# A change to a kernel

A Trainium2 kernel in raw Bass. Each change is traced through the code before it is run; then its result is given, and at the end why.

## The inputs

From the reference program:

~~~python
kernel_name = 'mk_gnn_resnorm_d1_gnn_r16_6e1e0a'
~~~

The reference program's inputs, by name, type and shape:

~~~text
x: float32 [3125, 128]
src: int32 [103125]
dst: int32 [103125]
L0_gnn_Wq1: float32 [128, 512]
L0_gnn_bq1: float32 [512]
L0_gnn_Wk1: float32 [128, 512]
L0_gnn_bk1: float32 [512]
L0_gnn_Wv1: float32 [128, 512]
L0_gnn_bv1: float32 [512]
L0_gnn_Ws1: float32 [128, 512]
L0_gnn_bs1: float32 [512]
L0_gnn_Wq2: float32 [512, 256]
L0_gnn_bq2: float32 [256]
L0_gnn_Wk2: float32 [512, 256]
L0_gnn_bk2: float32 [256]
L0_gnn_Wv2: float32 [512, 256]
L0_gnn_bv2: float32 [256]
L0_gnn_Ws2: float32 [512, 128]
L0_gnn_bs2: float32 [128]
~~~

## The kernel

This version passes the check below. Parts that the changes do not touch are left out, as marked.

~~~python
from contextlib import ExitStack
import concourse.bass as bass
import concourse.mybir as mybir
F32 = mybir.dt.float32
F16 = mybir.dt.float16
BF16 = mybir.dt.bfloat16
I32 = mybir.dt.int32
ALU = mybir.AluOpType
ACT = mybir.ActivationFunctionType
AX = mybir.AxisListType
RMAX = bass.bass_isa.ReduceOp.max
N = 3125
TP = 125
NT = N // TP
C = 128
H1, H2 = 4, 2
E = 103125
CE = 125
NCH = E // CE
CG = 11
CP = NCH // CG
PT = 4
PW = PT * TP
PIECES = [(a, min(a + PW, N)) for a in range(0, N, PW)]
NP = len(PIECES)
EXP_PARTS = ((0, 1), (2, 3), (4, 5, 6))
LEAD = 5
ROW_SPLIT = ((0, 112), (112, TP))
SA = 5
SB = N // SA
NB = 2
WR = NB * TP
WD = WR // SA
NW = -(-N // (2 * WD)) * 2
HB = -(-SB // 2)
KF = 15
KF0, KF1 = 9, 5
ROWS_BY_ACT = (4, 9, 11, 13)
RING = 5
PAD = -1.0
BIG = 2.0 ** 100
SCALE = float(C) ** -0.5
TINY = 1e-30
NO_EDGE = 1e28
P_UP = 2.0 ** 14
V_UP = 2.0 ** 12
EXPONENT = 0x7F800000
INVERSE = 254 << 23
EPS_DENOM = 1e-16
EPS_NORM = 1e-5
def blocks_of(k):
    return [v for v, has in enumerate((k < KF0, k >= KF1)) if has]
def wait(eng, sem, value):
    if not (isinstance(value, int) and value <= 0):
        eng.wait_ge(sem, value)
def tiles_of(p):
    return range(PIECES[p][0] // TP, PIECES[p][1] // TP)
def build(nc, x, src, dst, Wq1, bq1, Wk1, bk1, Wv1, bv1, Ws1, bs1,
          Wq2, bq2, Wk2, bk2, Wv2, bv2, Ws2, bs2, out):
    mask_dram = nc.dram_tensor("mask_scratch", (NW * WD, N), F32, kind="Internal").ap()
    hT_dram = nc.dram_tensor("hT_scratch", (NT, C, H1 * TP), F32, kind="Internal").ap()
    with ExitStack() as ctx:
        def sb(name, shape, dt=F32):
            return ctx.enter_context(nc.sbuf_tensor(name, shape, dt))
        ident = sb("ident", [C, C])
        h_max = sb("h_max", [C, H1, NT, 1])
        xres = sb("xres", [TP, NT, C])
        with ExitStack() as lay:
            def sb1(name, shape, dt=F32):
                return lay.enter_context(nc.sbuf_tensor(name, shape, dt))
            layer1 = {
                "featT": sb1("xT", [C, NT, 1, TP]),
                "KT": sb1("KT1", [C, H1, 2, N], F16),
                "V": sb1("V1", [TP, NT, H1, 2, C], F16),
                "v_back": sb1("v_back1", [C, H1 * C]),
                "Wq": sb1("Wq1_sb", [C, 1, H1 * C]),
                "Ws": sb1("Ws1_sb", [C, 1, H1 * C]),
                "bq": sb1("bq1_sb", [C, H1]),
                "bs": sb1("bs1_sb", [TP, H1 * C]),
            }
            mask_and_projections(nc, x, src, dst, Wk1, bk1, Wv1, bv1, Wq1, bq1, Ws1, bs1, bs2,
                                 ident, xres, layer1, mask_dram)
            attention(nc, 1, H1, 1, layer1, mask_dram, ident, hT_dram=hT_dram, h_max=h_max)
        with ExitStack() as lay:
            def sb2(name, shape, dt=F32):
                return lay.enter_context(nc.sbuf_tensor(name, shape, dt))
            layer2 = {
                "featT": sb2("hT", [C, NT, H1, TP]),
                "KT": sb2("KT2", [C, H2, 2, N], F16),
                "V": sb2("V2", [TP, NT, H2, 2, C], F16),
                "v_back": sb2("v_back2", [C, H2 * C]),
                "Wq": sb2("Wq2_sb", [C, H1, H2 * C]),
                "Ws": sb2("Ws2_sb", [C, H1, C]),
                "bq": sb2("bq2_sb", [C, H2]),
            }
            y = sb2("y", [TP, NT, C])
            stats = sb2("stats", [TP, NT, 6])
            projections2(nc, Wk2, bk2, Wv2, bv2, Wq2, bq2, Ws2, layer2, hT_dram, h_max, ident)
            attention(nc, 2, H2, H1, layer2, mask_dram, ident, xres=xres, y=y, stats=stats)
            layer_norm(nc, y, stats, out)
class Scales:
    def __init__(self, nc, sb, sem, layer, H, KC, W, v_row, bias_cols, v_back, abs_w, up, bank, ident):
        self.nc, self.H, self.KC, self.W = nc, H, KC, W
        self.v_row, self.cols = v_row, bias_cols
        self.v_back, self.abs_w, self.bank, self.ident = v_back, abs_w, bank, ident
        self.top = sb(f"feature_max{layer}", [C, KC])
        self.top_b = sb(f"feature_max_b{layer}", [C, KC, C])
        self.abs_rows = sb(f"bias_rows{layer}", [C, 3, H * C])
        self.up = up
        names = ("abs_weights", "feature_bounds", "bounds_summed", "ratio", "root", "scales", "scale_columns", "scaled")
        (self.s_abs, self.s_top, self.s_bound, self.s_ratio, self.s_root, self.s_up, self.s_colp, self.s_scaled) = (
            sem(f"{n}_ready{layer}") for n in names)
    def magnitudes(self, act):
        for i in range(3):
            act.activation(self.abs_w[:, i, :, :], self.W[i][:, :, :], ACT.Abs).then_inc(self.s_abs, 1)
            act.activation(self.abs_rows[:, i, :], self.v_row[:, :] if i == 2 else self.abs_rows[:, i, :], ACT.Abs).then_inc(self.s_abs, 1)
    def root(self, act):
        act.wait_ge(self.s_ratio, 1)
        act.activation(self.up[:, 0, :], self.up[:, 0, :], ACT.Sqrt).then_inc(self.s_root, 1)
    def bounds(self, pe):
        pe.wait_ge(self.s_abs, 6)
        pe.wait_ge(self.s_top, 1)
        for i in range(3):
            for k in range(self.KC):
                last = pe.matmul(self.bank[i][:, 0:self.H * C], self.top_b[:, k, :], self.abs_w[:, i, k, :],
                                 start=k == 0, stop=k == self.KC - 1)
            last.then_inc(self.s_bound, 1)
    def columns(self, pe):
        pe.wait_ge(self.s_up, 1)
        for i in range(2):
            for h in range(self.H):
                n = i * self.H + h
                last = pe.matmul(self.bank[4][:, n:n + 1], self.up[0:1, i, h * C:(h + 1) * C], self.ident[0:1, 0:1],
                                 start=True, stop=True)
        last.then_inc(self.s_colp, 1)
    def largest(self, dve, link, features):
        link(dve.tensor_reduce(self.top[:, :], features, AX.XY, ALU.max, apply_absolute_value=True))
        dve.tensor_copy(self.top_b[:, :, :], self.top[:, :].unsqueeze(2).broadcast_to([C, self.KC, C])
                        ).then_inc(self.s_top, 1)
    def scale(self, dve, link):
        up, bound, H = self.up, self.abs_rows, self.H
        def power(to, of):
            link(dve.tensor_scalar(to.bitcast(I32), of.bitcast(I32), EXPONENT, None, ALU.bitwise_and))
        def inverse(to, of, sem=None):
            link(dve.tensor_scalar(to.bitcast(I32), of.bitcast(I32), -1, INVERSE, ALU.mult, ALU.add), sem)
        for i in range(3):
            dve.wait_ge(self.s_bound, i + 1)
            ins = dve.scalar_tensor_tensor(bound[:, i, :], self.bank[i][:, 0:H * C], TINY, bound[:, i, :], ALU.max, ALU.add)
        link(ins)
        power(up[:, 0, :], bound[:, 0, :])
        inverse(up[:, 0, :], up[:, 0, :])
        dve.tensor_tensor(up[:, 0, :], bound[:, 1, :], up[:, 0, :], ALU.mult).then_inc(self.s_ratio, 1)
        power(self.v_back[:, :], bound[:, 2, :])
        inverse(up[:, 2, :], self.v_back[:, :])
        dve.tensor_scalar(self.v_back[:, :], self.v_back[:, :], 1.0 / (V_UP * P_UP), None, ALU.mult)
        link(dve.tensor_scalar(up[:, 2, :], up[:, 2, :], V_UP, None, ALU.mult))
        dve.wait_ge(self.s_root, 1)
        power(up[:, 0, :], up[:, 0, :])
        inverse(up[:, 1, :], up[:, 0, :], self.s_up)
        for i in (0, 2, 1):
            w = self.W[i]
            factor = up[:, i, :].unsqueeze(1).broadcast_to([C, self.KC, H * C])
            dve.tensor_tensor(w[:, :, :], w[:, :, :], factor, ALU.mult).then_inc(self.s_scaled, 1)
        dve.tensor_tensor(self.v_row[:, :], self.v_row[:, :], up[:, 2, :], ALU.mult).then_inc(self.s_scaled, 1)
        dve.wait_ge(self.s_colp, 1)
        for i in range(2):
            b = self.cols[i]
            dve.tensor_tensor(b[:, :], b[:, :], self.bank[4][:, i * H:(i + 1) * H], ALU.mult).then_inc(self.s_scaled, 1)
        self.wait_scaled(dve)
    def wait_weights(self, eng):
        eng.wait_ge(self.s_scaled, 2)
    def wait_scaled(self, eng):
        eng.wait_ge(self.s_scaled, 6)
def mask_and_projections(nc, x, src, dst, Wk, bk, Wv, bv, Wq, bq, Ws, bs, bs2,
                         ident, xres, L, mask_dram):
    xT, KT, V = L["featT"], L["KT"], L["V"]
    with ExitStack() as ctx:
        def sb(name, shape, dt=F32):
            return ctx.enter_context(nc.sbuf_tensor(name, shape, dt))
        def sem(name):
            return ctx.enter_context(nc.semaphore(name))
        Wk_sb, Wv_sb = sb("Wk1_sb", [C, 1, H1 * C]), sb("Wv1_sb", [C, 1, H1 * C])
        bk_sb, bv_sb = sb("bk1_sb", [C, H1]), sb("bv1_sb", [C, H1 * C])
        work = sb("work", [C, 5 * 512])
        abs_w = work[:, 0:3 * H1 * C].rearrange("c (i k n) -> c i k n", i=3, k=1)
        k_now = work[:, 3 * H1 * C:].rearrange("c (i n) -> c i n", i=2)
        v_now = sb("v_now", [TP, 2, H1, C])
        bs2_sb = sb("bs2_sb", [TP, C])
        ends_i = sb("ends_i", [CP, 2, CG * CE], I32)
        ends_f = ends_i[:, :, :].bitcast(F32)
        digit = sb("digit", [CE, NCH])
        at_least = v_now[:, :, :, :].rearrange("p i h c -> p (i h c)")[:, 0:NCH]
        row_of, col_of = sb("row_of", [CE, NCH + KF]), sb("col_of", [CE, NCH + KF])
        dstE, srcE = row_of[:, 0:NCH], col_of[:, 0:NCH]
        rows, cols = sb("rows", [CE, WR], F16), sb("cols", [CE, 2 * HB], F16)
        base = sb("base", [CE, NW])
        hot = sb("hot", [C, RING * (WR + 2 * HB)], BF16)
        row_hot = hot[0:CE, 0:RING * WR].rearrange("e (r n) -> e r n", r=RING)
        col_hot = hot[0:CE, RING * WR:].rearrange("e (r n) -> e r n", r=RING)
        up = hot[:, 0:2 * 3 * H1 * C].bitcast(F32).rearrange("c (i n) -> c i n", i=3)
        zeros = sb("zeros", [1, HB], BF16)
        tiny, big = sb("tiny", [TP, 1]), sb("big", [TP, 1])
        none, log = (work[0:TP, n * NB * 2 * HB:(n + 1) * NB * 2 * HB].rearrange("p (v b) -> p v b", v=NB) for n in range(2))
        win = sb("win", [CP, NW, CG])
        chunk_id = sb("chunk_id", [CP, CG])
        dmin, dmax = sb("dmin", [CP, CG]), sb("dmax", [CP, CG])
        below, touch = (sb(n, [CP, NW, CG]) for n in ("below", "touch"))
        span, span_all = sb("span", [CP, 4, NW]), sb("span_all", [CP, 4, NW])
        excess = sb("excess", [1, 3, NW])
        minus_rel, row_diff = sb("minus_rel", [CE, 2, KF]), sb("row_diff", [CE, 3, WR], BF16)
        one = sb("one", [CE, 1])
        first_c, steps_f, ends_cum, zero_row = (sb(n, [1, NW]) for n in ("first_c", "steps_f", "ends_cum", "zero_row"))
        end_c = sb("end_c", [1, NW])
        steps_i = sb("steps_i", [1, NW], I32)
        starts_f, offs_f = sb("starts_f", [1, NW]), sb("offs_f", [1, NW])
        table = sb("table", [1, 3, NW], I32)
        first_i = sb("first_i", [1, NW], I32)
        most, few = sb("most", [1, 1]), sb("few", [1, 1], I32)
        banks = ctx.enter_context(nc.psum_tensor("mask_banks", [C, 8, 512], F32))
        bank = [banks[:, i, :] for i in range(5)]
        def counts(u, v):
            i = 2 * NB * u + 2 * v
            return banks[0:TP, i:i + 2, 0:HB]
        s_ends = [sem("dst_loaded"), sem("src_loaded")]
        s_x, s_wk, s_bias, s_late = (sem(n) for n in ("x_loaded", "weights_loaded", "bias_loaded", "late_loaded"))
        s_ident0, s_ident, s_const = sem("ident_zeroed"), sem("ident_ready"), sem("const_ready")
        s_dve = sem("dve_chain")
        s_xtp, s_xt = sem("xT_in_psum"), sem("xT_ready")
        s_kp, s_k = sem("key_in_psum"), sem("key_ready")
        s_vp, s_v = sem("value_in_psum"), sem("value_ready")
        s_ep, s_e = sem("ends_in_psum"), sem("ends_ready")
        s_span, s_all = sem("span_ready"), sem("span_reduced")
        s_table = sem("table_ready")
        s_hot, s_hot_free = sem("hot_ready"), sem("hot_free")
        s_rel, s_diff, s_row_act = sem("relative_rows_ready"), sem("row_difference_ready"), sem("rows_by_act_ready")
        s_cnt = sem("count_in_psum")
        s_none, s_log, s_masked = sem("none_ready"), sem("logarithm_ready"), sem("mask_ready")
        s_stored = [sem("mask_stored_even"), sem("mask_stored_odd")]
# ... lines 239 to 243 left out
        def rows_cut(k):
            return slice(blocks_of(k)[0] * TP, (blocks_of(k)[-1] + 1) * TP)
        def ends_in(eng, which, dram):
            eng.dma_start(ends_i[:, which, :], dram.rearrange("(p n) -> p n", p=CP)).then_inc(s_ends[which], 16)
        XG = 4
        x_groups = [range(a, min(a + XG, NT)) for a in range(0, NT, XG)]
        EG = 6
        e_groups = [(w, g, min(g + EG, CG)) for w in range(2) for g in range(0, CG, EG)]
        KB, VB, EB = (0, 1), (2, 3), (0, 1)
        with nc.Block() as block:
# ... lines 254 to 268 left out
            def _(act):
# ... lines 270 to 301 left out
                def evacuate(w, u, step):
                    v = step // 2
                    if step == 0:
                        act.wait_ge(s_cnt, w + 1)
                    if step % 2 == 0:
                        wait(act, s_stored[v], 16 * len(ROW_SPLIT) * w)
                        act.activation(log[:, v, :].rearrange("p (a b) -> p a b", a=2), counts(u, v), ACT.Ln,
                                       bias=tiny[:, 0:1]).then_inc(s_log, 1)
                    else:
                        act.activation(none[:, v, :].rearrange("p (a b) -> p a b", a=2), counts(u, v), ACT.Relu,
                                       bias=big[:, 0:1], scale=-BIG).then_inc(s_none, 1)
                NA = len(ROWS_BY_ACT)
                def row_difference(w, u, n):
                    k = ROWS_BY_ACT[n]
                    if n == 0:
                        act.wait_ge(s_rel, w + 1)
                    wait(act, s_row_act, NA * (w + 1) + max(n - 2, 0))
                    act.activation(row_diff[:, n % 3, rows_cut(k)], rows[:, rows_cut(k)], ACT.Square,
                                   bias=minus_rel[:, u, k:k + 1]).then_inc(s_diff, 1)
                def make_rows(w, u, n):
                    k = ROWS_BY_ACT[n]
                    act.wait_ge(s_diff, NA * w + n + 1)
                    act.wait_ge(s_hot_free, KF * w + k + 1)
                    act.activation(row_hot[:, k % RING, rows_cut(k)], row_diff[:, n % 3, rows_cut(k)], ACT.Relu,
                                   bias=one[:, 0:1], scale=-1.0).then_inc(s_row_act, 1)
                def first_rows(w, u):
                    row_difference(w, u, 0)
                    row_difference(w, u, 1)
                    make_rows(w, u, 0)
                def other_rows(w, u, last=None):
                    for n in range(1, NA + 1):
                        if last is not None and n <= 2 * NB:
                            evacuate(last, 1 - u, n - 1)
                        if n + 1 < NA:
                            row_difference(w, u, n + 1)
                        if n < NA:
                            make_rows(w, u, n)
# ... lines 339 to 377 left out
                def link(ins):
                    steps[0] += 1
                    ins.then_inc(s_digit, 1)
                    pool.wait_ge(s_digit, steps[0])
# ... lines 382 to 405 left out
            def _(dve):
                chain = [0]
                def link(ins, sem=None):
                    chain[0] += sem is None
                    ins.then_inc(sem or s_dve, 1)
                    dve.wait_ge(sem or s_dve, chain[0] if sem is None else 1)
                dve.memset(zeros[:, :], 0.0).then_inc(s_hot_free, RING)
                dve.memset(row_of[:, NCH:NCH + KF], PAD).then_inc(s_row_act, len(ROWS_BY_ACT))
                dve.memset(col_of[:, NCH:NCH + KF], PAD)
                dve.memset(zero_row[:, :], 0.0).then_inc(s_none, 2 * NB)
# ... lines 416 to 486 left out
                def one_hot(u, row, col, w):
                    dve.tensor_scalar(row_hot[:, u, :], rows[:, :], row, base[:, bass.ds(w, 1)],
                                      ALU.subtract, ALU.is_equal)
                    dve.tensor_scalar(col_hot[:, u, :], cols[:, :], col, None, ALU.is_equal).then_inc(s_hot, 1)
                is_few = dve.value_load(few[0:1, 0:1], min_val=0, max_val=1)
                with dve.If(is_few > 0):
                    with dve.Fori(0, NW // 2) as i:
                        for u in range(2):
# ... lines 495 to 497 left out
                            row_w, col_w = row_of[:, bass.ds(c0, KF)], col_of[:, bass.ds(c0, KF)]
                            dve.wait_ge(s_row_act, len(ROWS_BY_ACT) * w)
                            dve.tensor_scalar(minus_rel[:, u, :], row_w, base[:, bass.ds(w, 1)], -1.0,
                                              ALU.add, ALU.mult).then_inc(s_rel, 1)
                            for k in range(KF):
                                dve.wait_ge(s_hot_free, KF * w + k + 1)
                                if k not in ROWS_BY_ACT:
                                    cut = rows_cut(k)
                                    dve.tensor_scalar(row_hot[:, k % RING, cut], rows[:, cut], row_w[:, k:k + 1],
# ... lines 507 to 521 left out
            def _(pe):
# ... lines 523 to 555 left out
                def product(u, hot, blocks, k=None):
                    for v in blocks:
                        for a in range(2):
                            ins = pe.matmul(counts(u, v)[:, a, :], row_hot[:, hot, v * TP:(v + 1) * TP],
                                            col_hot[:, hot, a * HB:(a + 1) * HB], start=k == (0, KF1)[v], stop=False,
                                            skip_group_check=True)
                    ins.then_inc(s_hot_free, 1)
                def add_zeros(u, width, first):
                    for v in range(NB):
                        for a in range(2):
                            ins = pe.matmul(counts(u, v)[:, a, 0:width], zeros[:, 0:TP], zeros[:, 0:width], start=first,
                                            stop=not first, skip_group_check=True)
                    return ins
                is_few = pe.value_load(few[0:1, 0:1], min_val=0, max_val=1)
                with pe.If(is_few > 0):
                    with pe.Fori(0, NW // 2) as i:
                        for u in range(2):
                            w = 2 * i + u
                            pe.wait_ge(s_none, NB * w + NB)
                            for k in range(KF):
                                pe.wait_ge(s_hot, KF * w + k + 1)
                                if k in ROWS_BY_ACT:
                                    pe.wait_ge(s_row_act, len(ROWS_BY_ACT) * (w + 1) + ROWS_BY_ACT.index(k) + 1)
                                product(u, k % RING, blocks_of(k), k)
                            add_zeros(u, 1, False).then_inc(s_cnt, 1)
# ... lines 581 to 593 left out
def projections2(nc, Wk, bk, Wv, bv, Wq, bq, Ws, L, hT_dram, h_max, ident):
    hT, KT, V = L["featT"], L["KT"], L["V"]
    with ExitStack() as ctx:
        def sb(name, shape, dt=F32):
            return ctx.enter_context(nc.sbuf_tensor(name, shape, dt))
        def sem(name):
            return ctx.enter_context(nc.semaphore(name))
# ... lines 601 to 605 left out
        bank = [ctx.enter_context(nc.psum_tensor(f"proj_bank{i}", [C, 512], F32)) for i in range(5)]
# ... lines 607 to 616 left out
            def _(sp):
                sp.dma_start(Wk_sb[:, :, :], Wk.rearrange("(k c) n -> c k n", c=C)).then_inc(s_w, 16)
                sp.dma_start(L["Wq"][:, :, :], Wq.rearrange("(k c) n -> c k n", c=C)).then_inc(s_w, 16)
                sp.dma_start(Wv_sb[:, :, :], Wv.rearrange("(k c) n -> c k n", c=C)).then_inc(s_w, 16)
                for i, b in enumerate((bk, bq)):
                    sp.dma_start(scales.abs_rows[:, i, :], b.partition_broadcast(C)).then_inc(s_rows, 16)
                sp.dma_start(bv_sb[:, :], bv.partition_broadcast(C)).then_inc(s_rows, 16)
                for p in range(NP):
                    t0, t1 = tiles_of(p)[0], tiles_of(p)[-1] + 1
                    sp.dma_start(hT[:, t0:t1, :, :].rearrange("c t h n -> c t (h n)"),
                                 hT_dram[t0:t1].rearrange("t c n -> c t n")).then_inc(s_h[p], 16)
# ... lines 628 to 646 left out
            def _(pool):
                for t in range(NT):
                    pool.wait_ge(s_v, t + 1)
                    pool.tensor_copy(V[:, t, :, 0, :], v_now[:, t % 2, :, :]).then_inc(s_vhi, 1)
# ... lines 651 to 653 left out
                def link(ins, sem=None):
                    chain[0] += sem is None
                    ins.then_inc(sem or s_dve, 1)
                    dve.wait_ge(sem or s_dve, chain[0] if sem is None else 1)
# ... lines 658 to 660 left out
                def value_low(t):
                    dve.wait_ge(s_vhi, t + 1)
                    dve.tensor_tensor(V[:, t, :, 1, :], v_now[:, t % 2, :, :], V[:, t, :, 0, :], ALU.subtract).then_inc(s_vlo, 1)
# ... lines 664 to 700 left out
def attention(nc, layer, H, KC, L, mask_dram, ident, hT_dram=None, h_max=None, xres=None, y=None, stats=None):
    featT, KT, V, v_back, Wq, Ws, bq = (L[n] for n in ("featT", "KT", "V", "v_back", "Wq", "Ws", "bq"))
    W = H * C if layer == 1 else C
    with ExitStack() as ctx:
        def sb(name, shape, dt=F32):
            return ctx.enter_context(nc.sbuf_tensor(f"{name}_l{layer}", shape, dt))
        def bank(name):
            return ctx.enter_context(nc.psum_tensor(f"{name}_l{layer}", [C, 512], F32))
        def sem(name):
            return ctx.enter_context(nc.semaphore(f"{name}_l{layer}"))
        q_now = sb("q_now", [C, 2, TP])
        QT = sb("QT", [C, 2, 2, TP], F16)
# ... lines 713 to 726 left out
        S = [bank(f"score{i}") for i in range(3)]
        T = [bank(f"transposed{i}") for i in range(2)]
# ... lines 729 to 742 left out
        EP = len(EXP_PARTS)
        def over_tiles(eng, body):
            body(0, 0, 0)
            with eng.Fori(0, (NT - 3) // 2) as i:
                body(2 * i + 1, i, 1)
                body(2 * i + 2, i + 1, 0)
            body(NT - 2, (NT - 2) // 2, 1)
            body(NT - 1, (NT - 1) // 2, 0)
        def is_first(t):
            return isinstance(t, int) and t == 0
        def exists(t):
            return not isinstance(t, int) or t < NT
        def ahead(t, h, n):
            return t + (h + n) // H, (h + n) % H
        def score_bank(h, p):
            return S[(p + h % 2) % 3]
        def score_bank_back(h, p):
            banks = [(q + g) % 3 for g in range(2) for q in range(NP)]
            n = h % 2 * NP + p
            return next(d for d in range(1, len(banks)) if banks[n - d] == banks[n])
        def flip_bank(h, p):
            return T[(h * NP + p) % 2]
# ... lines 765 to 767 left out
                def load_mask(t, parity):
                    for r0, r1 in ROW_SPLIT:
                        sp.dma_start(mask[r0:r1, parity, :], mask_dram[bass.ds(t * TP + r0, r1 - r0), :]
                                     ).then_inc(s_mask[parity], 16)
                def store_rowsT(t):
                    sp.wait_ge(s_r, t + 1)
                    sp.dma_start(hT_dram[bass.ds(t, 1)].rearrange("a p n -> (a p) n"), rowsT[:, :]).then_inc(s_stored, 16)
                def tile(t, i, parity):
                    if exists(t + 2):
                        sp.wait_ge(s_masked, NP * H * (t + 1))
                        load_mask(t + 2, parity)
                    if layer == 1:
                        store_rowsT(t)
# ... lines 781 to 787 left out
                def query_parts(n, u):
                    pool.wait_ge(s_qs, n + 1).then_inc(s_pool_seen, 1)
                    pool.tensor_copy(QT[:, u, 0, :], q_now[:, u, :]).then_inc(s_qh, 1)
                    pool.wait_ge(s_qh, n + 1)
                    pool.tensor_tensor(QT[:, u, 1, :], q_now[:, u, :], QT[:, u, 0, :], ALU.subtract).then_inc(s_q, 1)
# ... lines 793 to 824 left out
                def query(n, h):
                    act.wait_ge(s_qp, n + 1)
                    act.activation(q_now[:, h % 2, :], B_q[:, 0:TP], ACT.Identity, bias=bq_s[:, h:h + 1],
                                   scale=SCALE).then_inc(s_qs, 1)
                def rows_transposed(t):
                    act.wait_ge(s_rp, t + 1)
                    wait(act, s_stored, 16 * t)
                    wait(act, s_top, t)
                    act.activation(rowsT[:, :], B_skip[:, 0:H * TP], ACT.Relu).then_inc(s_r, 1)
                def exponentials(s, h, c):
                    if c == 0:
                        act.wait_ge(s_max, s + 1)
                    e = prob[:, h % 2, PIECES[EXP_PARTS[c][0]][0]:PIECES[EXP_PARTS[c][-1]][1]]
                    act.activation(e, e, ACT.Exp, bias=neg_max[:, h % 2:h % 2 + 1],
                                   accum_out=total[:, h % 2, c:c + 1]).then_inc(s_exp, 1)
                def high_part(s, h, p):
                    a, b = PIECES[p]
                    act.wait_ge(s_tp, NP * s + p + 1)
                    wait(act, s_pv, NP * (s - 1) + p + 1)
                    act.activation(probT[:, p, 0, 0:b - a], flip_bank(h, p)[0:TP, 0:b - a], ACT.Copy,
                                   scale=P_UP).then_inc(s_hi, 1)
# ... lines 846 to 889 left out
                def low_part(s, h, p):
                    a, b = PIECES[p]
                    dve.wait_ge(s_hi, NP * s + p + 1)
                    dve.scalar_tensor_tensor(probT[:, p, 1, 0:b - a], flip_bank(h, p)[0:TP, 0:b - a], P_UP,
                                             probT[:, p, 0, 0:b - a], ALU.mult, ALU.subtract).then_inc(s_t, 1)
# ... lines 895 to 910 left out
                def value_sum(s, h):
                    dve.wait_ge(s_pv, NP * (s + 1))
                    wait(dve, s_out, s - 1)
                    dve.tensor_copy(summed[:, h % 2, :], O[0:TP, C:2 * C]).then_inc(s_low, 1)
                    dve.wait_ge(s_low, s + 1)
                    dve.tensor_tensor(summed[:, h % 2, :], O[0:TP, 0:C], summed[:, h % 2, :], ALU.add).then_inc(s_sum, 1)
                def largest_features(t):
                    dve.wait_ge(s_r, t + 1)
                    dve.tensor_reduce(h_max[:, :, bass.ds(t, 1), 0], rowsT[:, :].rearrange("c (k n) -> c k n", k=H),
                                      AX.X, ALU.max).then_inc(s_top, 1)
# ... lines 921 to 961 left out
                def query(n, t, h):
                    wait(pe, s_qs, n)
                    for k in range(KC):
                        last = pe.matmul(B_q[:, 0:TP], Wq[:, k, h * C:(h + 1) * C],
                                         featT[:, bass.ds(t, 1), k, :].rearrange("c a n -> c (a n)"),
                                         start=k == 0, stop=k == KC - 1)
                    last.then_inc(s_qp, 1)
                def scores(s, h, p):
                    if p == 0:
                        pe.wait_ge(s_q, s + 1)
                    a, b = PIECES[p]
                    wait(pe, s_masked, NP * s + p + 1 - score_bank_back(h, p))
                    parts = ((0, 0), (0, 1), (1, 0))
                    for n, (i, j) in enumerate(parts):
                        last = pe.matmul(score_bank(h, p)[0:TP, 0:b - a], QT[:, h % 2, i, :], KT[:, h, j, a:b],
                                         start=n == 0, stop=n == len(parts) - 1)
                    last.then_inc(s_score, 1)
                def skip_product(t):
                    pe.wait_ge(s_feat, t + 1)
                    if layer == 1:
                        wait(pe, s_r, t)
                    else:
                        wait(pe, s_skip, t)
                    for k in range(KC):
                        last = pe.matmul(B_skip[0:TP, 0:W], feat_now[:, k, :], Ws[:, k, :], start=k == 0, stop=k == KC - 1)
                    last.then_inc(s_sp, 1)
                def rows_transposed(t):
                    pe.wait_ge(s_out, H * (t + 1))
                    for h in range(H):
                        last = pe.transpose(B_skip[:, h * TP:(h + 1) * TP], rows[:, h * C:(h + 1) * C], ident[0:TP, 0:TP])
                    last.then_inc(s_rp, 1)
                def transposes(s, p, h):
                    wait(pe, s_t, NP * s + p - 1)
                    c = next(c for c, pieces in enumerate(EXP_PARTS) if p in pieces)
                    pe.wait_ge(s_exp, EP * s + c + 1)
                    for i, t in enumerate(tiles_of(p)):
                        last = pe.transpose(flip_bank(h, p)[0:TP, i * TP:(i + 1) * TP], prob[:, h % 2, t * TP:(t + 1) * TP],
                                            ident[0:TP, 0:TP])
                    last.then_inc(s_tp, 1)
                def values(s, p, h):
                    pe.wait_ge(s_t, NP * s + p + 1)
                    if p == 0:
                        wait(pe, s_sum, s)
                    for i, t in enumerate(tiles_of(p)):
                        hi, lo = (probT[:, p, n, i * TP:(i + 1) * TP] for n in range(2))
                        pe.matmul(O[0:TP, 0:2 * C], hi, V[:, t, h, :, :].rearrange("p a c -> p (a c)"),
                                  start=t == 0, stop=False, skip_group_check=True)
                        last = pe.matmul(O[0:TP, 0:C], lo, V[:, t, h, 0, :], start=False, stop=t == NT - 1,
                                         skip_group_check=True)
                    last.then_inc(s_pv, 1)
# ... lines 1012 to 1043 left out
def layer_norm(nc, y, stats, out):
    with ExitStack() as ctx:
        moments = ctx.enter_context(nc.sbuf_tensor("moments", [TP, NT, 2], F32))
        dev = ctx.enter_context(nc.sbuf_tensor("dev", [TP, NT], F32))
        eps = ctx.enter_context(nc.sbuf_tensor("eps", [TP, 1], F32))
        s_eps, s_mom, s_dev, s_inv, s_y, s_outd = (ctx.enter_context(nc.semaphore(n)) for n in
# ... lines 1050 to 1052 left out
            def _(dve):
                dve.memset(eps[:, :], EPS_NORM).then_inc(s_eps, 1)
                for t in range(NT):
                    dve.bn_aggr(moments[:, t, :], stats[:, t, :]).then_inc(s_mom, 1)
                dve.wait_ge(s_dev, 1)
                dve.reciprocal(dev[:, :], dev[:, :]).then_inc(s_inv, 1)
                dve.wait_ge(s_inv, 1)
                for t in range(NT):
                    dve.tensor_scalar(y[:, t, :], y[:, t, :], moments[:, t, 0:1], dev[:, t:t + 1],
                                      ALU.subtract, ALU.mult).then_inc(s_y, 1)
            @block.scalar
            def _(act):
                act.wait_ge(s_eps, 1)
                act.wait_ge(s_mom, NT)
                act.activation(dev[:, :], moments[:, :, 1], ACT.Sqrt, bias=eps[:, 0:1]).then_inc(s_dev, 1)
            @block.sync
            def _(sp):
                sp.wait_ge(s_y, NT)
                sp.dma_start(out.rearrange("(t p) c -> p t c", p=TP), y[:, :, :]).then_inc(s_outd, 16)
                sp.wait_ge(s_outd, 16)
_INS = ["x", "src", "dst"] + ["L0_gnn_" + a + b + n for n in "12" for a, b in
                              (("W", "q"), ("b", "q"), ("W", "k"), ("b", "k"), ("W", "v"), ("b", "v"), ("W", "s"), ("b", "s"))]
def kernel(**inputs):
# ... lines 1076 to 1081 left out
    for name in _INS:
        a = _np.ascontiguousarray(inputs[name])
        arrays[f"in_{name}"] = a
        args.append(nc.dram_tensor(f"in_{name}", a.shape, _mybir.dt.from_np(a.dtype), kind="ExternalInput").ap())
    args.append(nc.dram_tensor("out", (N, C), F32, kind="ExternalOutput").ap())
# ... lines 1087 to 1090 left out
~~~

## The check

Each version is built for the chip and then run in the instruction-level simulator with its race detector on. The run must end, and the outputs must be finite and agree with the reference within bounds. A version can fail by a data race, a semaphore race, a deadlock, NaN or inf, wrong values, a read of memory that it has not written, or a refusal by the build. The simulator fills memory that was never written with NaN and refuses most reads of bytes that still belong to an earlier tile.

## Change 1, to the kernel above

~~~diff
--- before.py
+++ after.py
@@ -35,7 +35,7 @@
 HB = -(-SB // 2)
 KF = 15
 KF0, KF1 = 9, 5
-ROWS_BY_ACT = (4, 9, 11, 13)
+ROWS_BY_ACT = (3, 9, 12)
 RING = 5
 PAD = -1.0
 BIG = 2.0 ** 100
~~~

### Trace

1. The diff has one hunk: `ROWS_BY_ACT` goes from (4, 9, 11, 13) to (3, 9, 12). This changes which of the 15 chunks have their `row_hot` part made by the scalar engine. `NA`, `len(ROWS_BY_ACT)` and `ROWS_BY_ACT.index(k)` follow, and so do the preload and waits of `s_row_act`, the waits of `s_diff`, the `row_diff` slots (n % 3), the `row_hot` slots (k % 5), and the trip count of `other_rows`.

2. Blocks and ring slots. `blocks_of(3)` is [0], since 3 < 9 and 3 < 5. `blocks_of(9)` and `blocks_of(12)` are [1]. Each cut is therefore 125 columns wide, the same span that `product` reads for that k. The slots are 3, 4 and 2. The free wait `KF * w + k + 1` with a preload of 5 needs k − 4 products of the window when k is 9 or 12 (5 and 8), and for k = 3 it needs the last product but one of the window before. In each case that is the previous user of the slot, so reuse is ordered.

3. `s_row_act` counts. The preload by `.then_inc(s_row_act, len(ROWS_BY_ACT))` is 3, and each window adds 3. For n = 0, 1, 2, `row_difference` waits for 3(w + 1) + max(n − 2, 0) = 3(w + 1), meaning all rows of the windows before are made. The three `row_diff` slots 0, 1, 2 are used once each per window, so the earlier readers are done. PE waits for 3(w + 1) + index + 1: 4, 5, 6 in window 0, which are the values that the three makes reach. `make_rows` waits `s_diff` for 3w + n + 1, which agrees with three increments per window. These counts close.

4. Does DVE still cover every remaining chunk? `if k not in ROWS_BY_ACT` sends the other 12 chunks to DVE. The lines after it are partly left out, but `row_hot` has a producer for every k on the printed lines. `minus_rel` is filled for all 15 columns, so columns 3, 9 and 12 exist.

5. Trip count of `other_rows`. It runs `for n in range(1, NA + 1)`, and `evacuate(last, 1 - u, n - 1)` is called under `n <= 2 * NB`, with 2·NB = 4. Before, NA = 4 gave n = 1..4, hence steps 0, 1, 2, 3. Now n = 1..3, hence steps 0, 1, 2. Is step 3 issued elsewhere? Within this function it is not; the loop is the only place. The call sites are in left-out lines.
   - Step 0: `log` for v = 0, `s_log` + 1.
   - Step 1: `none` for v = 0, `s_none` + 1.
   - Step 2: `log` for v = 1, `s_log` + 1.
   - Step 3: `none` for v = 1, `s_none` + 1: lost.

6. Who waits on `s_none`? PE does: `pe.wait_ge(s_none, NB * w + NB)`. The preload is 2·NB = 4. Window 0 needs 2 and window 1 needs 4, so both pass. Window 2 needs 6. The evacuation of window 0, made during window 1's `other_rows`, now brings only 5 where it used to bring 6.

7. Could window 1's evacuation supply the sixth increment? In `other_rows(2, 0, last=1)`, trip n = 1 does step 0, then `row_difference` 2, then `make_rows(2, u, 1)` for k = 9. That make waits `s_hot_free` for 30 + 9 + 1 = 40. After windows 0 and 1 the count is 5 + 30 = 35, and the next five increments come from PE products of window 2, which sit behind PE's wait for 6. Step 1, which would raise `s_none` to 6, is in trip n = 2, behind that make on the same queue. The cycle is closed: ACT waits for PE and PE waits for ACT.

8. Is the loop reached that far? WD = 50, so NW = 32·2 = 64, and the loop runs 32 trips of two windows when `is_few > 0`. The other branch is left out. The constants fit the first branch: 50 destination rows at 33 edges each average 1650 edges, about 13.2 chunks against KF = 15.

9. Other places: the reader of `none` and `log` is left out. Any wait there for two `none` increments per window starves as well. The lost write of `none` for v = 1 could also give unwritten data, but that reader's wait is not shown, and the stall in window 2 holds on every schedule of the printed lines.

10. Weighing: ring slots, cuts and row counters all scale with the new tuple. The evacuation steps do not, because they ride on a loop of NA trips and need four. The forecast is a hang at window 2, with PE on `s_none` and ACT on `s_hot_free`; a data fault in the mask is a distant second.

Verdict before the run: it deadlocks (chance of passing: 3 in 100).

### Result

The version deadlocked.

~~~text
DeadlockException: Deadlock detected!
simulate(): machine quiescent with 8 timeline(s) still parked — deadlock:
  Core 0: PE waits for ACT, ACT waits for PE.
  The program has branches, so an instruction said to be still to come may never run.
  Core 0: PE is stuck at I-10881 (FusedRegOps, just before kernel.py:559): none_ready (Sem127) is 5 and must be >= 6. ACT I-359 (Activation, kernel.py:311) adds 1 on each pass of its loop, and ACT is stuck in that loop at I-400; 8 more instructions would add to it.
  Core 0: ACT is stuck at I-400 (Activation, kernel.py:325): hot_free (Sem122) is 35 and must be >= 40. PE I-1576 (Matmult, kernel.py:559) adds 1 on each pass of its loop, and PE is stuck in that loop at I-10881; 33 more instructions would add to it.
  Core 0: DVE is stuck at I-10843 (FusedRegOps, just before kernel.py:506): hot_free (Sem122) is 35 and must be >= 36. PE I-1576 (Matmult, kernel.py:559) adds 1 on each pass of its loop, and PE is stuck in that loop at I-10881; 33 more instructions would add to it.
  Core 0: SP is stuck at I-10824 (FusedRegOps, just before kernel.py:264): mask_ready (Sem129) is 1 and must be >= 2. PL I-588 (TensorTensor, kernel.py:404) adds 1 on each pass of its loop, and PL is stuck in that loop at I-592; 1 more instruction would add to it.
  Core 0: PL is stuck at I-592 (TensorTensor, kernel.py:404): none_ready (Sem127) is 5 and must be >= 6. ACT I-359 (Activation, kernel.py:311) adds 1
~~~

## Trying a fix

Steps 5 to 7 found it: PE sees `none_ready` at 5 of 6, ACT sees `hot_free` at 35 of 40. `other_rows` must make trips for all `2 * NB` evacuation steps as well as all `NA` rows; its printed range is where both meet.

~~~diff
--- before.py
+++ after.py
@@ -330,5 +330,5 @@
                     make_rows(w, u, 0)
                 def other_rows(w, u, last=None):
-                    for n in range(1, NA + 1):
+                    for n in range(1, max(NA, 2 * NB) + 1):
                         if last is not None and n <= 2 * NB:
                             evacuate(last, 1 - u, n - 1)
~~~

The fourth trip now runs only `evacuate` step 3, since both row guards are false at n = 4. Window 0's evacuation lifts `s_none` to 6 before window 2 on ACT's queue, with the logarithm of v = 1 still ahead of it. Rows 3, 9 and 12 keep closed counts and slots. The remaining risk is a left-out line that assumes four rows or places other evacuations; that seems small. Chance of passing: 93 in 100.

The patched version passed the check.

The run confirms that the fourth trip, on the simulator, ends the deadlock; the patched version was not run on a chip. The patch cures the fault: the lost `evacuate` step is issued again, in its old order behind the others. It gives up nothing of the change, since chunks 3, 9 and 12 stay on ACT. That window 0's evacuation precedes window 2 rests on left-out call sites, but the count of 5 and the pass agree with it.

## Why change 1 failed

The rule comes from the code: a loop that carries two kinds of work needs enough trips for the longer, here the larger of `NA - 1` and `2 * NB`. The text before the patch asked `other_rows` for trips for all `NA` rows, but `first_rows` makes row 0; the patch's `max(NA, 2 * NB)` is still enough. Before the change `NA` was 4 and equalled `2 * NB` by value alone; no printed line tied them. A chip would hang too, since its engines synchronise through the same semaphores, and the Trainium skill's page on debugging hangs lists unsatisfiable waits as a cause; not run there.

The trace in hindsight. Steps 5 to 7 decided it, and they hold. Step 5 left the call sites of `other_rows` unseen; the count in the message agrees with no other place having issued window 0's step 3 before the stall. Step 8 left the other branch unseen; the message puts the stall inside the window loop. Step 9's doubt about a starved reader is settled: PL is parked on `none_ready` as well. Its further worry, an unwritten second block of `none`, was never reached; the patched version issues that write again.

To carry over. When a tuple's length also sets the trip count of a loop carrying unrelated work, check that the new length still reaches every step of that work, here `len(ROWS_BY_ACT)` against `2 * NB`. Then recount the semaphores those steps raise.
